# A change to a kernel

A Trainium2 kernel in raw Bass. Each change is traced through the code before it is run; then its result is given, and at the end why.

## The inputs

From the reference program:

~~~python
kernel_name = 'mk_adj_preln_d4_adj_r2_0abb9e'
~~~

The reference program's inputs, by name, type and shape:

~~~text
x: float32 [2048, 128]
adj: float32 [2048, 2048]
L0_gnn_W: float32 [128, 128]
L0_gnn_b: float32 [128]
L1_gnn_W1: float32 [64, 128]
L1_gnn_W2: float32 [64, 64]
L1_gnn_W3: float32 [64, 128]
L1_gnn_U1: float32 [2, 128, 128]
L1_gnn_U2: float32 [2, 128, 128]
L1_gnn_ln_g: float32 [128]
L1_gnn_ln_b: float32 [128]
L2_gnn_W: float32 [128, 128]
L3_gnn_weight: float32 [128, 128]
L3_gnn_bias: float32 [128]
~~~

## The kernel

This version passes the check below. Parts that the changes do not touch are left out, as marked.

~~~python
from contextlib import ExitStack, contextmanager
import numpy as np
import concourse.bass as bass
from concourse import mybir
ALU = mybir.AluOpType
ACT = mybir.ActivationFunctionType
AX = mybir.AxisListType
F32 = mybir.dt.float32
I32 = mybir.dt.int32
U8 = mybir.dt.uint8
P = 128
N = 2048
NT = N // P
DA = 64
BK = 512
G = BK // P
NB = NT // G
# ... lines 18 to 46 left out
class Steps:
    def __init__(self, eng, sem):
        self.eng, self.sem, self.base, self.n = eng, sem, 0, 0
    def put(self, ins):
        ins.then_inc(self.sem, 1)
        self.n += 1
    def wait(self, back=0):
        self.eng.wait_ge(self.sem, self.base + self.n - back)
    def __call__(self, ins):
        self.put(ins)
        self.wait()
# ... lines 58 to 69 left out
def gnn_kernel(nc, x, adj, W0, b0, W1, W2, W3, U1, U2, ln_g, ln_b, L2W, L3W, b3, out):
# ... lines 71 to 77 left out
    with ExitStack() as ctx:
# ... lines 79 to 84 left out
        EA = sb("EA", [P, G, N])
        EB = row[:, 0:G, :]
# ... lines 87 to 118 left out
        M = EA[:, 2, :].rearrange("p (t c) -> p t c", c=P)
        xs = EA[:, 1, 0:BK]
        hs = EA[:, 1, BK:2 * BK]
        U = EA[:, 0, :].rearrange("p (t c) -> p t c", c=P)
# ... lines 123 to 140 left out
        soft, num, den, pa, pb, ahead, seen8, after, f_old = [se[:, m, :] for m in range(9)]
# ... lines 142 to 144 left out
        below = sb("below", [P, 2, G])
# ... lines 146 to 150 left out
        Fv = sb("Fv", [P, G])
# ... lines 152 to 165 left out
        hy = EA[:, 1, 2 * BK:2 * BK + 12 * NT].rearrange("p (m t) -> p m t", t=NT)
        sqj = EA[:, 3, 0:BK].rearrange("p (k c) -> p k c", c=P)
        hm = EA[:, 1, 2 * BK + 12 * NT:2 * BK + 13 * NT].bitcast(I32)
        PS = ctx.enter_context(nc.psum_tensor("PS", [P, 8, BK], F32))
        def bank(b):
            return PS[:, b, :]
# ... lines 172 to 175 left out
        names = """in_x in_small ident_ok expo_ok wt_t wt_ok nat_sum nat_act at_t at_out pw_in pw_out h_ready h_t h_st
# ... lines 177 to 179 left out
            ex_turned exT_ok z_mm z_ok m_mm h2_ok m_st m_t xc_ok xc_t xc_st xc_mm h3_ok h3_t h3_st
            mx_mm mx_sb af_in af_out out_ok bc_dma root_ok z_summed h3_sq mx_sq
            sure_steps ksum_ok mean_mm mean_ok lnz_ok gap_ok guess_steps guess_ok
            cs_ok at_saved un_half un_st un_t un_row un_pr un_z th_ok sum_ok roots_ok fin_sq bias_ok h2_t h2_st hw_mm x2_ok zero_ok
            ln_steps ln_sq ln_var ln_pow ln_root ln_y ln_t ln_ts ln_x ln_x2 h2_act diag_ok"""
        (in_x, in_small, ident_ok, expo_ok, wt_t, wt_ok, nat_sum, nat_act, at_t, at_out, pw_in, pw_out,
# ... lines 186 to 188 left out
         kept_ok, e_turned, e_copied, ex_mm, ex_ok, ex_turned, exT_ok, z_mm, z_ok,
         m_mm, h2_ok, m_st, m_t, xc_ok, xc_t, xc_st, xc_mm, h3_ok, h3_t, h3_st, mx_mm, mx_sb, af_in,
         af_out, out_ok, bc_dma, root_ok, z_summed, h3_sq, mx_sq, sure_steps,
         ksum_ok, mean_mm, mean_ok, lnz_ok, gap_ok, guess_steps, guess_ok,
         cs_ok, at_saved, un_half, un_st, un_t, un_row, un_pr, un_z, th_ok, sum_ok, roots_ok, fin_sq, bias_ok, h2_t, h2_st, hw_mm, x2_ok, zero_ok,
         ln_steps, ln_sq, ln_var, ln_pow, ln_root, ln_y, ln_t, ln_ts, ln_x, ln_x2, h2_act, diag_ok) = [sem(n) for n in names.split()]
        slab_in = [sem(f"slab_in{i}") for i in range(2)]
        nat_in = [sem(f"nat_in{i}") for i in range(G)]
        nat_eb = [sem(f"nat_eb{i}") for i in range(G)]
        x1_dma = [sem(f"x1_dma{i}") for i in range(NB)]
        at_back = [sem(f"at_back{i}") for i in range(NB)]
        out_done = [sem(f"out_done{i}") for i in range(2)]
        one_from = {"pe": (s_mm, h_t, ps_t, xc_mm, mx_mm, h3_t),
                    "act": (h_st, s_out, ps_st, mx_sb), "dve": (ps_row,)}
        def start_at_one(eng, name):
            for s in one_from[name]:
                eng.sem_inc(s, 1)
        BOTH = (0, NB)
        MEANS = P
        LN_ROOTS = 3 * NB + 5
        AHEAD_BLOCKS = NB - 1
        RING = G * AHEAD_BLOCKS
        LN_ORDER = ((0, 0), (1, 0), (0, 1), (1, 1), (2, 0), (2, 1))
        ORDER = (1, 2, 3, 0)
        def natural(t):
            return EA[:, t % G, :] if t < RING else EB[:, t % G, :]
        def natural_in(t):
            return (nat_in[t % G], 16 * (NB + 1 + t // G)) if t < RING else (nat_eb[t % G], 16)
        def turned_at(b, h):
            return bank(h if b < 2 else 4 + h)
        def summed_at(b, h):
            return bank(2 + h if b < 2 else 6 + h)
        def normed_at(b, second):
            return LN_ORDER.index((b, second)) + 1
        def summed_by_act(t):
            return t % (2 * G) == 2 * G - 1
        def row_sum_done(t):
            by_act = sum(summed_by_act(s) for s in range(t + 1))
            return (nat_act, by_act) if summed_by_act(t) else (nat_sum, t + 1 - by_act)
# ... lines 228 to 234 stand in the diff
                 (raw[0:DA, 1, :], W3), (raw[0:DA, 2, 0:DA], W2), (raw[:, 3, :], U1[0]), (raw[:, 4, :], U1[1]),
                 (raw[:, 5, :], U2[0]), (raw[:, 6, :], U2[1]), (raw[:, 7, :], L2W), (raw[:, 8, :], L3W)]
        def blk_tiles(i):
            return bass.ds(i * G, G)
        @block.sync
        def _(sp):
            for s in range(G):
                sp.dma_start(EA[:, s, :], adj_tiles[:, s, :]).then_inc(nat_in[s], 16)
                if s == 0:
                    sp.dma_start(K[:, :, :], x_rows).then_inc(in_x, 16)
            for t in range(G, NT):
                done, count = row_sum_done(t - G)
                sp.wait_ge(at_t, 4 * (t - G + 1))
                sp.wait_ge(done, count)
                sp.dma_start(EA[:, t % G, :], adj_tiles[:, t, :]).then_inc(nat_in[t % G], 16)
            sp.wait_ge(deg_s, 1)
            sp.dma_start(deg_dram, ST[1][0:NT, 0:P]).then_inc(deg_d1, 16)
            sp.wait_ge(deg_d1, 16)
            sp.wait_ge(at_t, 4 * NT)
            sp.dma_start(EA[:, 3, :], deg_dram.rearrange("t p -> (t p)").unsqueeze(0).to_broadcast([P, N]))\
# ... lines 255 to 278 left out
            sp.wait_ge(sum_ok, sums_by(2 * NB - 1, 1) + 2 * (G - 1))
# ... lines 280 to 282 left out
            for t in range(RING):
# ... lines 284 to 287 left out
            for t in range(RING, NT):
                natural_load(t)
            back(5)
            sp.wait_ge(z_ok, 2 * NT)
# ... lines 292 to 302 left out
        def _(pool):
# ... lines 304 to 351 left out
            for i, (b, second) in enumerate(LN_ORDER):
# ... lines 353 to 381 left out
        def _(pe):
# ... lines 383 to 387 left out
            with pe.Fori(0, NB) as i:
                for s in range(G):
                    t = i * G + s
                    pe.wait_ge(nat_in[s], 16 * (i + 1))
                    for b in range(4):
                        pe.wait_ge(at_out, 4 * t + b + 1)
                        for k in range(4):
                            j = 4 * b + k
                            tr = turn(bank(4 + b)[:, k * P:(k + 1) * P], EA[:, s, j * P:(j + 1) * P])
# ... lines 397 to 429 left out
            def unit_sums(u):
# ... lines 431 to 436 left out
                left = hr if p == 0 else Xf
                for j in range(NT):
                    if j % HALF == 0:
                        pe.wait_ge(slab_in[j // HALF], 16 * (u + 1))
                    mm = pe.matmul(bank(6)[:, 2 * P:4 * P], left[:, j, :], slab[:, j, :],
# ... lines 442 to 444 left out
                    if j == 0:
                        for k in range(2):
                            pe.matmul(bank(6)[:, (2 + k) * P:(3 + k) * P], left[:, 2 * c + k, :], ident[:, :],
# ... lines 448 to 504 left out
            def queries(step, g):
# ... lines 506 to 511 left out
                if gi > 2:
                    pe.wait_ge(z_ok, G * (gi - 1 if gi == NB + 1 else gi - 2))
# ... lines 514 to 552 left out
            def unit(step, g, u, early=False):
                pe.wait_ge(mean_ok, NB * step + (2 if early else min(g + 3, NB)))
                if step + g > 0:
                    pe.wait_ge(z_ok, G * (NB * step + g))
                unit_sums(u)
                unit_rows(u)
            def result_turned(step, g, k):
# ... lines 560 to 562 left out
                if c > 0:
                    pe.wait_ge(z_ok, c)
# ... lines 565 to 575 left out
            def attend(step, g, k, between=None):
                gi = NB * step + g
                left = hr if step == 0 else xa_rows
# ... lines 579 to 584 left out
                def turns(b):
# ... lines 586 to 588 left out
                    elif u == 0:
# ... lines 590 to 594 left out
                def mults(b):
# ... lines 596 to 599 left out
                    for n in range(4):
                        j = 4 * b + n
                        mm = pe.matmul(bank(6)[:, 0:P], stg[b % 2][:, n * P:(n + 1) * P], left[:, j, :],
                                       start=(j == 0), stop=(j == NT - 1))
                    mm.then_inc(ex_mm, 1)
                turns(0)
                turns(1)
                if k > 0:
                    result_turned(step, g, k - 1)
                if between:
                    between()
                mults(0)
                if k > 0:
                    projected(step, g, k - 1)
                turns(2)
                mults(1)
                turns(3)
                mults(2)
                mults(3)
                if k == G - 1:
                    result_turned(step, g, k)
                    projected(step, g, k)
            def rows_turned(b, h):
                pe.wait_ge(ln_y, G * (b + 1))
                if b == 1:
                    pe.wait_ge(ln_ts, h + 1)
                for k in range(2):
                    tr = turn(turned_at(b, h)[:, k * P:(k + 1) * P], R[:, G * b + 2 * h + k, :])
                tr.then_inc(ln_t, 1)
            def rows_summed(b, h):
                pe.wait_ge(ln_ts, 2 * b + h + 1)
                if b == 0:
                    pe.wait_ge(late_in, 16)
                    pe.wait_ge(bc_dma, 3 * 16)
                    pe.wait_ge(diag_ok, 1)
                elif b == 1:
                    pe.wait_ge(ln_x2, 2 * (h + 1))
                else:
                    pe.wait_ge(z_ok, NT + RING)
                for k in range(2):
                    to = summed_at(b, h)[:, k * P:(k + 1) * P]
                    pe.matmul(to, ST[0][:, (2 * h + k) * P:(2 * h + k + 1) * P], WT[:, U1T, :], start=True, stop=False)
                    pe.matmul(to, ident[:, :], K[:, G * b + 2 * h + k, :], start=False, stop=False)
                    mm = pe.matmul(to, ident[:, :], BC[:, LNB, :], start=False, stop=True)
                mm.then_inc(ln_x, 1)
            def multiplied(t):
                here, count = natural_in(t)
                pe.wait_ge(here, count)
                if t < RING:
                    pe.wait_ge(h2_act, G * (t // G + 1))
                else:
                    pe.wait_ge(h2_ok, 1)
                for n in range(4):
                    mm = pe.matmul(bank(n), hr[:, t, :], natural(t)[:, n * BK:(n + 1) * BK],
                                   start=(t == 0), stop=(t == NT - 1))
                mm.then_inc(m_mm, 1)
            def blocks_ahead(k):
                if k > 0:
                    rows_summed((k - 1) // 2, (k - 1) % 2)
                rows_turned(k // 2, k % 2)
            def later_keys(n):
                pe.wait_ge(exT_ok, G * (n + 1))
                pe.matmul(bank(n)[0:DA, :], WT[:, W3T, 0:DA], xaT[:, n * BK:(n + 1) * BK],
                          start=True, stop=True).then_inc(k_mm, 1)
            for step in range(STEPS):
                if step == 0:
                    pe.wait_ge(q_out, 1)
                    pe.wait_ge(zero_ok, NB)
                    for n in range(3):
                        pe.wait_ge(k_out, n + 1)
                        logit_part(0, n)
                        if n < 2:
                            logit_part(1, n)
                    hr_turned(3)
                    keys_of(3)
                    pe.wait_ge(k_out, 4)
                    pe.wait_ge(zero_ok, NB + 1)
                    logit_part(0, 3).then_inc(logits_ok, 1)
                    means(0, 0)
                    logit_part(1, 3)
                    pe.wait_ge(mean_ok, 1)
# ... lines 681 to 712 left out
                                blocks_ahead(k)
                        else:
                            if k > 0:
                                logits(step, 1, k)
                            if k < UNITS_IN[NB * step]:
                                unit(step, 0, units_by(NB * step) + k, True)
                    if g < NB - 2:
                        queries(step, g + 2)
                        means(step, g + 2)
                        logits(step, g + 2, 0)
                    gi = NB * step + g
                    for u in range(units_by(gi) + (G if g == 0 else 0), units_by(gi + 1)):
                        unit(step, g, u)
                if step == 0:
                    later_keys(2)
                    pe.wait_ge(q_out, NB + 1)
                    for n in range(3):
                        pe.wait_ge(k_out, NB + n + 1)
                        logit_part(0, n)
                    for k in range(G):
                        attend(0, NB - 1, k)
            rows_summed(1, 1)
            pe.wait_ge(ln_x2, 2 * G)
            for t in range(G):
                multiplied(t)
            for h in range(2):
                rows_turned(2, h)
                rows_summed(2, h)
            for t in range(G, 2 * G + 2):
                multiplied(t)
            for k in range(G):
                attend(1, NB - 1, k)
            def h2_turned(b):
                for k in range(4):
                    tr = turn(bank(4 + b)[:, k * P:(k + 1) * P], hr[:, b * G + k, :])
                tr.then_inc(h2_t, 1)
            pe.wait_ge(z_ok, 2 * NT)
            pe.wait_ge(h2_act, RING)
            for b in range(AHEAD_BLOCKS):
                h2_turned(b)
            for t in range(2 * G + 2, RING):
                multiplied(t)
            pe.wait_ge(h2_ok, 1)
            h2_turned(NB - 1)
            for t in range(RING, NT):
                multiplied(t)
            for n in range(NB):
                pe.wait_ge(m_st, n + 1)
                pe.wait_ge(h2_st, n + 1)
                for k in range(4):
# ... lines 763 to 770 left out
            def combined(i, part):
                q = i % 2
                if part == 0:
# ... lines 774 to 778 left out
                elif part == 1:
# ... lines 780 to 806 left out
            for part in range(3):
                combined(NB - 1, part)
# ... lines 809 to 829 left out
        def _(act):
# ... lines 831 to 840 left out
            for i in range(NB):
                for s in range(G):
                    t = i * G + s
                    if summed_by_act(t):
# ... lines 845 to 848 left out
                        act.activation(row_junk, EA[:, s, :], ACT.Copy, accum_out=nd[:, t:t + 1]).then_inc(done, 1)
# ... lines 850 to 871 left out
            def column_sums(j0, j1):
                for j in range(j0, j1):
                    if j > 1:
                        act.wait_ge(sums, j - 1)
                    act.activation(EA[:, j % 2, :].rearrange("p (u c) -> p u c", c=UNIT), AT[:, :, j, :], ACT.Copy,
# ... lines 877 to 939 left out
            def exponential(step, g, k):
                gi = NB * step + g
                E = EA if g % 2 == 0 else EB
# ... lines 943 to 964 left out
            def sums_below(step, g, m, tiles):
                gi = NB * step + g
                E = EA if g % 2 == 0 else EB
                th = guesses[g % 2][:, 0, :]
                n = sums_by(gi, m)
                act.wait_ge(th_ok, 2 * (gi - gi // NB - 1) + m + 1)
                n += 2 * tiles[0]
                for k in tiles:
                    for f, func in enumerate((ACT.Relu, ACT.Sign)):
                        if n > 1:
                            act.wait_ge(sum_ok, n - 1)
                        act.activation(act_junk[f], E[:, k, :], func, scale=-1.0, bias=th[:, k:k + 1],
                                       accum_out=below[:, f, k:k + 1]).then_inc(sum_ok, 1)
                        n += 1
            def attend(step, g, k, between=None):
                gi = NB * step + g
                def result_out(k):
# ... lines 982 to 987 left out
                    if step == 0:
                        copy(R[:, t, :], bank(7)[:, P:2 * P]).then_inc(z_ok, 1)
                    else:
                        act.activation(R[:, t, :], bank(7)[:, P:2 * P], ACT.Copy, accum_out=rs[:, t:t + 1])\
                           .then_inc(z_ok, 1)
# ... lines 993 to 1016 left out
            def first_norm(b):
                act.wait_ge(z_ok, NT + G * (b + 1))
                if b > 0:
                    act.wait_ge(ln_sq, G * (normed_at(b, 0) - 1))
                squared_rows(b, R)
            def first_scaled(b):
                act.wait_ge(ln_root, normed_at(b, 0))
                for k in range(G):
                    t = b * G + k
                    act.activation(R[:, t, :], R[:, t, :], ACT.Identity, scale=es[:, t:t + 1], bias=ri[:, t:t + 1])\
                       .then_inc(ln_y, 1)
            def turned_out(b, h):
                act.wait_ge(ln_t, 2 * b + h + 1)
                if b > 0:
                    act.wait_ge(ln_x, 2 * (b - 1) + h + 1)
                copy(ST[0][:, 2 * h * P:2 * (h + 1) * P], turned_at(b, h)[:, 0:2 * P]).then_inc(ln_ts, 1)
            def summed_out(b, h):
                act.wait_ge(ln_x, 2 * b + h + 1)
                for k in range(2):
                    t = b * G + 2 * h + k
                    act.activation(K[:, t, :], summed_at(b, h)[:, k * P:(k + 1) * P], ACT.Copy,
                                   accum_out=rs[:, t:t + 1]).then_inc(ln_x2, 1)
            def second_norm(b):
                act.wait_ge(ln_x2, G * (b + 1))
                act.wait_ge(ln_sq, G * (normed_at(b, 1) - 1))
                squared_rows(b, K)
            def second_scaled(b):
                act.wait_ge(ln_root, normed_at(b, 1))
                for k in range(G):
                    t = b * G + k
                    act.activation(hr[:, t, :], K[:, t, :], ACT.Relu, scale=es[:, t:t + 1], bias=ri[:, t:t + 1])\
                       .then_inc(h2_act, 1)
            def blocks_ahead(k):
                if k == 0:
                    first_scaled(0)
                    turned_out(0, 0)
                    first_norm(1)
                elif k == 1:
                    summed_out(0, 0)
                    turned_out(0, 1)
                    first_scaled(1)
                elif k == 2:
                    summed_out(0, 1)
                    turned_out(1, 0)
                    second_norm(0)
                else:
                    summed_out(1, 0)
                    turned_out(1, 1)
                    second_scaled(0)
            for step in range(STEPS):
                if step == 1:
                    keys_of(1, 3)
                for k in range(G):
                    exponential(step, 0, k)
                guess(step, 0)
                queries(step, 1)
                u = sum(UNITS_IN[:NB * step])
                for g in range(NB):
                    last = sum(UNITS_IN[:NB * step + g + 1])
                    more = g < NB - 1
                    def unit_next():
                        nonlocal u
                        if u < last:
                            unit(u)
                            u += 1
                    if more:
                        exponential(step, g + 1, 0)
                    elif step == 0:
                        keys_of(1, 0)
                        keys_of(1, 1)
                        queries(1, 0)
                    if step == 1 and not more:
                        act.wait_ge(un_z, 2 * UNITS)
                        first_norm(0)
                    for k in range(G):
                        if g > 0:
                            attend(step, g - 1, k, (lambda: guess(step, g + 1)) if more and k == G - 1 else None)
                            if step == 1 and not more:
                                blocks_ahead(k)
                        if g == 0 and k > 0:
                            exponential(step, 1, k)
                        if g > 0 and more and k < G - 1:
                            exponential(step, g + 1, k + 1)
                        if g == 0:
                            if k == G - 1:
                                guess(step, 1)
                            unit_next()
# ... lines 1104 to 1110 stand in the diff
                        sums_below(step, g + 1, 1, (2,))
                    while u < last:
                        unit_next()
                if step == 0:
                    keys_of(1, 2)
                else:
                    summed_out(1, 1)
                    second_norm(1)
                    first_norm(2)
                    second_scaled(1)
                    first_scaled(2)
                    for h in range(2):
                        turned_out(2, h)
                        summed_out(2, h)
                    second_norm(2)
                    second_scaled(2)
                for k in range(G):
                    attend(step, NB - 1, k)
            for b in range(NB):
                act.wait_ge(h2_t, b + 1)
                copy(XT[:, b * BK:(b + 1) * BK], bank(4 + b)).then_inc(h2_st, 1)
            for n in range(NB):
                act.wait_ge(m_mm, NT)
                if n > 1:
                    act.wait_ge(m_t, n - 1)
                copy(ST[n % 2][:, :], bank(n)).then_inc(m_st, 1)
            act.wait_ge(m_t, NB)
            for i in range(NB + 1):
                if i > 0:
                    c = i - 1
                    b = ORDER[c]
                    act.wait_ge(h3_t, 1 + c + 1)
                    act.wait_ge(mx_mm, 1 + c)
                    copy(hs, bank(1)).then_inc(h3_st, 1)
                    for k in range(G):
# ... lines 1146 to 1183 left out
        def _(dve):
            v = Steps(dve, dve_steps)
            GP = [P, G, P]
            def tt(o, x0, x1, op):
                return dve.tensor_tensor(o, x0, x1, op)
            def ts(o, x0, s1, op1, s2=None, op2=None):
                return dve.tensor_scalar(o, x0, s1, s2, op1, op2) if op2 is not None else \
                    dve.tensor_scalar(o, x0, s1, None, op1)
            def stt(o, x0, s, op0, x1, op1, **k):
                return dve.scalar_tensor_tensor(out=o, in0=x0, scalar=s, in1=x1, op0=op0, op1=op1, **k)
            def total(o, x0, op=ALU.add):
                return dve.tensor_reduce(o, x0, AX.X, op)
            def squares(c, sq):
                for k in range(G):
                    v.put(stt(sq[:, k, :], c[:, k, :], 1.0, ALU.mult, c[:, k, :], ALU.mult,
                              accum_out=sm[:, 0, k:k + 1]))
                v.wait()
                ts(sm[:, 2, :], sm[:, 0, :], 1.0 / P, ALU.mult, LN_EPS, ALU.add).then_inc(pw_in, 1)
            def scaled(dst, c, count):
                dve.wait_ge(pw_out, count)
                for k in range(G):
                    v.put(ts(dst[:, k, :], c[:, k, :], sm[:, 3, k:k + 1], ALU.mult, 0.0, ALU.max))
                v.wait()
                dve.sem_inc(h_ready, 1)
            start_at_one(dve, "dve")
            v.put(dve.memset(ones[:, :], 1.0))
            v(dve.memset(fl[:, :], 0))
            dve.wait_ge(in_x, 16)
            dve.wait_ge(expo_ok, 2)
            sq_early = XT[:, BK:2 * BK].rearrange("p (k c) -> p k c", c=P)
            for i in range(NB):
                for s in range(G):
                    t = i * G + s
                    if not summed_by_act(t):
                        dve.wait_ge(nat_in[s], 16 * (i + 1))
                        total(nd[:, t:t + 1], EA[:, s, :]).then_inc(nat_sum, 1)
                    if s == 0:
                        dve.wait_ge(h_t, 1 + i)
                        xb = K[:, i * G:(i + 1) * G, :]
                        v(total(sm[:, 0, :], xb))
                        v(ts(sm[:, 1, :], sm[:, 0, :], 1.0 / P, ALU.mult))
                        v(tt(T[:, :, :], xb, over(sm[:, 1, :], GP), ALU.subtract))
                    if s == 1:
                        squares(T, sq_early)
                    if s == 2:
                        scaled(T, T, i + 1)
            for done, count in (row_sum_done(NT - 2), row_sum_done(NT - 1)):
# ... lines 1231 to 1250 left out
            sq_mid = EA[:, 2, 0:BK].rearrange("p (k c) -> p k c", c=P)
            junk0 = EA[:, 2, BK:2 * BK].bitcast(U8).rearrange("p (u c) -> p u c", c=UNIT)
            degrees = EA[:, 3, :].rearrange("p (u c) -> p u c", c=UNIT)
# ... lines 1254 to 1260 left out
            for b in range(NB):
# ... lines 1262 to 1266 left out
                v.wait()
# ... lines 1268 to 1271 left out
                v.wait()
                dve.sem_inc(x1_ok, 1)
                v(ts(sm[:, 1, :], sm[:, 0, :], 1.0 / P, ALU.mult))
                v(tt(T[:, :, :], xb, over(sm[:, 1, :], GP), ALU.subtract))
# ... lines 1276 to 1297 left out
            class Guess:
                def __init__(self, rows_):
                    self.th, self.th_neg, self.fval, self.step_u, self.inv_slope, self.rZ, self.Tt, self.margin, \
# ... lines 1301 to 1307 left out
            def row_maxima(gi):
                for k in range(G):
                    row_max(gi, k, k % 2)
                    if k == 0:
                        logit_mean(gi)
# ... lines 1313 to 1318 left out
            def logit_mean(gi):
                par = gi % 2
                dve.wait_ge(mean_mm, gi + 1)
                ts(mean, PS[:, 6, MEANS + G * par:MEANS + G * par + G], 1.0 / N, ALU.mult).then_inc(mean_ok, 1)
            def guess_gap(gi):
# ... lines 1324 to 1328 left out
                v(tt(gap, lnz, mean, ALU.subtract))
                v(ts(gap, gap, 1e-6, ALU.max, 30.0, ALU.min))
                tt(top_ln, gap, lnz, ALU.add).then_inc(gap_ok, 1)
            def guess_first(gi):
# ... lines 1333 to 1335 left out
                v.put(ts(q.Tt, z, TOP_P, ALU.mult))
# ... lines 1337 to 1342 left out
                v.wait()
                v.put(ts(q.th, q.th, 1.0, ALU.min))
                v.put(tt(q.spare, z, q.Tt, ALU.subtract))
                v.put(tt(q.inv_slope, q.inv_slope, q.rZ, ALU.mult))
                v(ts(q.rZ, q.rZ, -BEND, ALU.mult))
            def bracket(w, gi):
# ... lines 1349 to 1354 left out
                w.put(tt(br[:, 2:4, :], twice(z), twice(guess_of[par].Tt), ALU.subtract))
                w.put(ts(br[:, 4:6, :], twice(guess_of[par].Tt), -1.0, ALU.mult))
# ... lines 1357 to 1364 left out
            class Dyn:
# ... lines 1366 to 1368 left out
                def put(self, ins):
                    ins.then_inc(self.sem, 1)
                    self.n += 1
                def wait(self, back=0):
                    dve.wait_ge(self.sem, self.at + (self.n - back))
                def __call__(self, ins):
                    self.put(ins)
                    self.wait()
# ... lines 1377 to 1400 left out
            def a_round(E, w, gi, window, clips):
                Tt = guess_of[gi % 2].Tt
                for k in range(G):
                    w.put(stt(junks[k], E[:, k, :], t_[:, k:k + 1], ALU.is_ge, E[:, k, :],
                              ALU.mult, accum_out=Fv[:, k:k + 1]))
                w.wait()
                w.put(tt(new[:, 2:4, :], twice(Fv[:, :]), twice(Tt), ALU.subtract))
                w.put(tt(up[:, :], Fv[:, :], Tt, ALU.is_ge))
                w(tt(dn[:, :], Fv[:, :], Tt, ALU.is_lt))
# ... lines 1410 to 1416 left out
                w.put(tt(s_(3), br[:, 3, :], br[:, 4, :], ALU.subtract))
                w.put(stt(s_(2), lo, window / 2, ALU.mult, br[:, 3, :], ALU.add))
                w.put(tt(s_(4), br[:, 6, :], br[:, 1, :], ALU.subtract))
# ... lines 1420 to 1426 left out
            def more_rounds(E, gi, window):
                load_more()
                with dve.While(lambda: dve.snap(more[0])):
                    w = Dyn(round_steps, rounds, 38)
                    a_round(E, w, gi, window, [clip[:, 0:1], clip[:, 1:2]])
                    w.put(tt(s_(5), hi, lo, ALU.subtract))
                    w(ts(clip[:, 0:1], clip[:, 0:1], 1.25, ALU.mult, 0.5, ALU.min))
                    w.put(stt(s_(2), s_(5), 0.5, ALU.mult, lo, ALU.add))
                    w(ts(bi[:, :], clip[:, 0:1], 0.5, ALU.is_ge))
                    w.put(ts(clip[:, 1:2], clip[:, 0:1], -1.0, ALU.mult, 1.0, ALU.add))
                    w(dve.copy_predicated(new[:, 0:6:5, :], bi[:, :].unsqueeze(1).to_broadcast([P, 2, G]),
                                          twice(s_(2))))
                    unfinished(w, window)
                    w.end()
                    load_more()
            def mass_above(E, gi, k):
                v.put(stt(junks[k], E[:, k, :], guess_of[gi % 2].th[:, k:k + 1], ALU.is_ge, E[:, k, :],
                          ALU.mult, accum_out=Fv[:, k:k + 1]))
# ... lines 1445 to 1454 stand in the diff
            def stepped(q, reach, least=-REACH):
                v(ts(q.step_u, q.step_u, reach, ALU.min, least, ALU.max))
                v.put(ts(pa, q.step_u, 2.0, ALU.add))
                v(ts(pb, q.step_u, -1.0, ALU.mult, 2.0, ALU.add))
                v.put(tt(pa, pa, q.th, ALU.mult))
                v(dve.reciprocal(pb, pb))
                v(tt(q.th, pa, pb, ALU.mult))
                v(tt(q.th, q.th, q.th_neg, ALU.min))
            def first_step(q):
                v.put(tt(pa, q.fval, q.rZ, ALU.mult))
                bounded(q)
                v.put(tt(q.step_u, q.fval, q.inv_slope, ALU.mult))
                v(ts(pa, pa, 1.0, ALU.add))
                v(dve.reciprocal(pa, pa))
                v(tt(q.step_u, q.step_u, pa, ALU.mult))
                stepped(q, REACH)
            def remember(q, m):
                v.put(ts(soft, q.th, SOFT[m], ALU.mult))
                v.put(stt(num, q.step_u, -1.0, ALU.mult, q.step_u, ALU.max))
                v.put(dve.tensor_copy(f_old, q.fval))
# ... lines 1475 to 1480 left out
            def next_step(q, m):
                v.put(tt(den, q.fval, f_old, ALU.subtract))
                bounded(q)
                if m == 1:
                    v.put(ts(pb, q.fval, 1.0 - LEAN, ALU.mult))
                v(stt(den, den, -1.0, ALU.mult, den, ALU.max))
                v(tt(den, den, soft, ALU.add))
                if m == 1:
                    v.put(stt(q.fval, q.fval, 1.0 + LEAN, ALU.mult, pb, ALU.max))
                v(dve.reciprocal(den, den))
                if m == 1:
                    v.put(tt(q.fval, q.fval, ahead, ALU.add))
                v(tt(q.inv_slope, num, den, ALU.mult))
                v(tt(q.step_u, q.fval, q.inv_slope, ALU.mult))
                stepped(q, REACH_HI if m == 1 else REACH)
            def third_sum(E, gi, between):
                q = guess_of[gi % 2]
                mass_above(E, gi, 0)
                remember(q, 1)
                mass_above(E, gi, 1)
                v.wait(1)
                weigh(q)
                mass_above(E, gi, 2)
                v.wait(1)
                weighed()
                between()
                mass_above(E, gi, 3)
                v.wait()
                surplus(q)
                next_step(q, 1)
            def first_sums(E, gi, between):
                q = guess_of[gi % 2]
                for k in range(G):
                    mass_above(E, gi, k)
                v.wait()
# ... lines 1516 to 1518 left out
                mass_above(E, gi, 0)
                remember(q, 0)
                mass_above(E, gi, 1)
                v.wait(1)
                weigh(q)
                mass_above(E, gi, 2)
                v.wait(1)
                weighed()
                mass_above(E, gi, 3)
                v.wait()
# ... lines 1529 to 1532 left out
            def scanned(w, L, LS, n, first):
# ... lines 1534 to 1536 left out
                w.wait()
# ... lines 1538 to 1542 left out
            def crossing_checked(q):
                n = WINDOW
                scanned(v, L, LS, n, q.fval)
# ... lines 1546 to 1551 left out
                v.put(ts(s_(4), q.fval, 0.0, ALU.is_ge))
# ... lines 1553 to 1556 left out
            def ties(w):
                for k in range(G):
                    w(stt(tied, cands[k], s4[:, 0, k:k + 1], ALU.is_equal, cands[k], ALU.mult,
                          accum_out=Fv[:, k:k + 1]))
                w(ts(s_(3), s_(0), 1.5, ALU.mult))
                w(tt(fl[:, TIE:TIE + G], Fv[:, :], s_(3), ALU.is_gt))
            def cut(E, Tt):
                for k in range(G):
                    load_more(TIE + k)
                    with dve.If(dve.snap(more[0])):
                        c = Dyn(sure_steps, sures, 8)
                        c(stt(tied, cands[k], s4[:, 0, k:k + 1], ALU.is_equal, cands[k], ALU.mult,
                              accum_out=Fv[:, k:k + 1]))
                        c.put(dve.tensor_tensor_scan(E[:, k, :], tied, tied, 0.0, ALU.add, ALU.max))
                        c(tt(s4[:, 2, k:k + 1], Sk[:, k:k + 1], Tt[:, k:k + 1], ALU.subtract))
                        c(tt(s4[:, 2, k:k + 1], s4[:, 2, k:k + 1], Fv[:, k:k + 1], ALU.subtract))
                        c(tt(s4[:, 3, k:k + 1], s4[:, 0, k:k + 1], s4[:, 2, k:k + 1], ALU.subtract))
# ... lines 1574 to 1577 left out
            def surely(w, E, gi):
# ... lines 1579 to 1584 left out
                w.wait()
# ... lines 1586 to 1588 left out
                w.wait()
                crossing(w, V, CU, TOP)
                masked(w, E)
                w.wait()
                ties(w)
                any_row(w)
            def doubtful():
                v.wait()
# ... lines 1597 to 1605 left out
            def group(E, gi, left):
                q = guess_of[gi % 2]
                nq = guess_of[1 - gi % 2]
                def next_max(k):
                    if left > 0:
                        row_max(gi + 1, k, k % 2)
                if gi in BOTH:
                    def early():
                        logit_mean(gi + 1)
                        next_max(0)
                    first_sums(E, gi, early)
                    third_sum(E, gi, lambda: next_max(1))
                else:
                    third_sum(E, gi, lambda: next_max(1))
                for k in range(G):
                    if gi > 0:
                        dve.wait_ge(e_turned, 4 * (G * (gi - 1) + k + 1))
                    under(v, E, q.th, k, accum_out=Lw[:, k:k + 1])
                    v.wait()
                    if k == G - 1:
                        v.put(tt(q.fval, q.spare, Lw[:, :], ALU.subtract))
                    for s in range(SETS):
                        if s == SETS // 2 and k < 2:
                            next_max(k + 2)
                        if s == SETS // 2 and k == 2 and left > 0:
                            guess_gap(gi + 1)
                        v.put(dve.max(tops[0][:, k, s * TOP:(s + 1) * TOP], cands[k][:, s * N // SETS:(s + 1) * N // SETS]))
# ... lines 1633 to 1640 stand in the diff
                    if m > 0:
                        for k in range(G):
                            v.put(dve.match_replace(tops[m % 2][:, k, :], L[:, k, (m - 1) * TOP:m * TOP],
                                                    tops[(m - 1) % 2][:, k, :], 0.0))
                        v.wait()
# ... lines 1646 to 1655 stand in the diff
                if left > 1:
                    row_max(gi + 2, 0)
                load_more()
                masked(v, E)
                with dve.If(dve.snap(more[0])):
                    v.wait()
                    load_more(UNSURE)
                    with dve.If(dve.snap(more[0])):
                        w = Dyn(sure_steps, sures, 52)
                        surely(w, E, gi)
                        w.settle()
                        w.end()
                    cut(E, q.Tt)
                v.wait()
                v(ts(Sk[:, :], Sk[:, :], 1e-12, ALU.max))
                dve.reciprocal(rS[:, gi % 2, :], Sk[:, :]).then_inc(kept_ok, 1)
# ... lines 1672 to 1681 stand in the diff
                total(ksum[0:DA, :], ksum4[0:DA, :]).then_inc(ksum_ok, 1)
                row_maxima(NB * step)
                guess_gap(NB * step)
                guess_first(NB * step)
                if step == 0:
                    dve.wait_ge(at_saved, 16 * UNITS)
                    dve.wait_ge(ps_mm, NB)
                for g in range(NB):
                    group(EA if g % 2 == 0 else EB, NB * step + g, NB - 1 - g)
            dve.wait_ge(late_in, 16)
            dve.wait_ge(h2_act, RING)
            dve.wait_ge(bc_dma, 3 * 16)
            sq = [ST[q][:, :].rearrange("p (k c) -> p k c", c=P) for q in range(2)]
            def tiles(b):
                return slice(b * G, (b + 1) * G)
            def mean_of():
                v.wait()
                v(ts(sm[:, 1, :], sm[:, 0, :], 1.0 / P, ALU.mult))
            def squared(x0, scratch, q):
# ... lines 1701 to 1703 left out
                v.wait()
                v(ts(sm[:, 2 + 2 * q, :], sm[:, 0, :], 1.0 / P, ALU.mult, LN_EPS, ALU.add))
                dve.sem_inc(pw_in, 1)
            def norm_b(b):
                v(tt(K[:, tiles(b), :], K[:, tiles(b), :], BC[:, LNB, :].unsqueeze(1).to_broadcast(GP), ALU.add))
                dve.wait_ge(z_ok, 2 * NT)
                v(ts(sm[:, 1, :], rs[:, tiles(b)], 1.0 / P, ALU.mult))
                Rb = R[:, tiles(b), :]
                v(tt(Rb, Rb, over(sm[:, 1, :], GP), ALU.subtract))
                squared(Rb, sq[0], 0)
            def norm_c(b):
# ... lines 1715 to 1717 left out
                v.wait()
# ... lines 1719 to 1722 left out
                v(tt(hr[:, tiles(b), :], K[:, tiles(b), :], over(sm[:, 1, :], GP), ALU.subtract))
                squared(hr[:, tiles(b), :], sq[1], 1)
            def norm_d(b):
# ... lines 1726 to 1728 left out
                v.wait()
# ... lines 1730 to 1752 left out
            for i in range(NB):
# ... lines 1754 to 1765 left out
                v(tt(h3[:, :, :], K[:, tiles(b), :], over(sm[:, 1, :], GP), ALU.subtract))
# ... lines 1767 to 1770 left out
                v.wait()
# ... lines 1772 to 1779 left out
            def artanh(outs, between):
# ... lines 1781 to 1789 left out
                v(tt(h_(8), h_(8), h_(9), ALU.subtract))
# ... lines 1791 to 1809 left out
            v.wait()
# ... lines 1811 to 1825 left out
            v.wait()
# ... lines 1827 to 1843 left out
            for b in range(NB):
# ... lines 1845 to 1848 left out
                v.wait()
                dve.sem_inc(y_ok, 1)
            v.wait()
            for b in range(NB):
# ... lines 1853 to 1862 left out
                v.wait()
# ... lines 1864 to 1879 left out
                v.wait()
# ... lines 1881 to 1898 left out
~~~

## The check

Each version is built for the chip and then run in the instruction-level simulator with its race detector on. The run must end, and the outputs must be finite and agree with the reference within bounds. A version can fail by a data race, a semaphore race, a deadlock, NaN or inf, wrong values, a read of memory that it has not written, or a refusal by the build. The simulator fills memory that was never written with NaN and refuses most reads of bytes that still belong to an earlier tile. The race detector takes semaphore waits and drains, with what follows from them, as order. Queue order serves between TensorE's matmuls and transposes, except in the row-tile case below; on another engine it does not order a compute instruction's write after an earlier compute instruction's read, whatever the distance. It also counts as data races, when nothing orders them, two engines on one PSUM bank and 32-partition quadrant, reads included; two matmuls from different row tiles of one tiling mode into one bank and quadrant; and two Pool instructions in which different Q7 cores both read or both write the same 16 partitions, the cores being counted from each operand's start partition. A wait on an engine's compute instruction covers its earlier compute instructions. Most reads of SBUF or PSUM bytes last written under another tensor's name are refused, padding included.

## Change 1, to the kernel above

~~~diff
--- before.py
+++ after.py
@@ -228,7 +228,7 @@
         def half(gi, k):
             return 4 * (k % 2) if gi in BOTH else 0
         def sums_by(gi, m=0):
-            return 2 * ((2 * G - 1) * (gi - gi // NB - 1) + G * m)
+            return 2 * (G - 1) * (2 * (gi - gi // NB - 1) + m)
         block = ctx.enter_context(nc.Block())
         raw = hr
         small = [(W0s, W0), (BC[:, B0, :], b0.unsqueeze(0).to_broadcast([P, P])), (raw[0:DA, 0, :], W1),
@@ -1104,7 +1104,7 @@
                     if g < NB - 2:
                         queries(step, g + 2)
                     if more:
-                        sums_below(step, g + 1, 0, (0, 1, 2, 3))
+                        sums_below(step, g + 1, 0, (0, 1, 2))
                         unit_next()
                         sums_below(step, g + 1, 1, (0, 1))
                         unit_next()
@@ -1445,10 +1445,15 @@
             def surplus(q):
                 v(tt(q.fval, Fv[:, :], q.Tt, ALU.subtract))
             def surplus_below(q, gi, m):
-                dve.wait_ge(sum_ok, sums_by(gi, m) + 2 * (G - m))
+                dve.wait_ge(sum_ok, sums_by(gi, m) + 2 * (G - 1))
                 v.put(stt(pa, below[:, 1, :], float(N), ALU.add, q.th, ALU.mult))
                 v(tt(pb, below[:, 0, :], q.spare, ALU.add))
                 v(stt(q.fval, pa, -0.5, ALU.mult, pb, ALU.add))
+            def last_tile(q, gi):
+                mass_above(EA if gi % 2 == 0 else EB, gi, G - 1)
+                v.wait()
+            def last_surplus(q):
+                v(tt(q.fval[:, G - 1:G], Fv[:, G - 1:G], q.Tt[:, G - 1:G], ALU.subtract))
             def bounded(q):
                 v(tt(is_neg[:, :], q.fval, q.margin, ALU.is_lt))
                 v.put(dve.copy_predicated(q.th_neg, is_neg[:, :], q.th))
@@ -1633,8 +1638,6 @@
                     if k == 2 and left > 0:
                         guess_first(gi + 1)
                         dve.sem_inc(th_ok, 1)
-                if left > 1:
-                    logit_mean(gi + 2)
                 v.wait()
                 v.put(total(seen8, tops[0][:, :, TOP - 1:SETS * TOP:TOP], ALU.max))
                 for m in range(WINDOW // TOP):
@@ -1646,10 +1649,14 @@
                     for k in range(G):
                         v.put(dve.max(L[:, k, m * TOP:(m + 1) * TOP], tops[m % 2][:, k, :]))
                     v.wait()
+                if left > 1:
+                    logit_mean(gi + 2)
                 crossing_checked(q)
                 doubtful()
                 if left > 0:
+                    last_tile(nq, gi + 1)
                     surplus_below(nq, gi + 1, 0)
+                    last_surplus(nq)
                     first_step(nq)
                     dve.sem_inc(th_ok, 1)
                     remember(nq, 0)
@@ -1672,10 +1679,9 @@
                 if left > 0:
                     v(tt(pa, soft, nq.inv_slope, ALU.mult))
                     v(tt(num, num, pa, ALU.add))
-                    mass_above(EB if gi % 2 == 0 else EA, gi + 1, G - 1)
-                    v.wait()
+                    last_tile(nq, gi + 1)
                     surplus_below(nq, gi + 1, 1)
-                    v(tt(nq.fval[:, G - 1:G], Fv[:, G - 1:G], nq.Tt[:, G - 1:G], ALU.subtract))
+                    last_surplus(nq)
                     next_step(nq, 0)
             for step in range(STEPS):
                 dve.wait_ge(k_out, 4 * (step + 1))
~~~

### Trace

1. The hunks, in order.
 - `sums_by`: from 2·(7x + 4m) to 6·(2x + m), with x = gi − gi//NB − 1. It feeds the `sum_ok` thresholds on SP, ACT and DVE.
 - ACT call: the m=0 pass covers tiles (0,1,2), no longer (0,1,2,3). It touches `below` and `sum_ok`.
 - `surplus_below`: the wait becomes base + 6 for both passes. New helpers `last_tile` (E tile 3, `junks[3]`, `Fv[:,3]`) and `last_surplus` (`q.fval[:,3]`).
 - `logit_mean(gi + 2)` moves from before the top-8 window to after it (PSUM bank 6, `mean`, `mean_ok`).
 - The m=0 step gains `last_tile` before and `last_surplus` after `surplus_below`.
 - The m=1 step uses the helpers in place of the same lines.

2. Count of `sum_ok`. `sums_below` runs for group gi = 1,2,3,5,6,7, giving x = 0,1,2,3,4,5. Each tile yields two increments (Relu, Sign). The m=0 pass gives 6, and the m=1 passes (0,1) and (2,) give 4 + 2 = 6.
 - Group 1: base 0 for m=0, ending at 6. `sums_by(1,1)` = 6, ending at 12.
 - Group 5: x=3, base 36, three finished groups of 12 = 36.
 - Group 7: x=5, m=1 base 66, ending at 72. SP waits `sums_by(7,1) + 2*(G-1)` = 72, and the total is 6·12 = 72.

 The counts close.

3. ACT's own waits. For group 1, m=1, tile 2: n = 6 + `2 * tiles[0]` = 10, so it waits `sum_ok` ≥ 9. Ten instructions have incremented by then. Tile 0 of m=1 begins at n=6 and waits for 5. Each threshold is one less than what was issued, so the two `act_junk` buffers keep their two-instruction distance.

4. `th_ok`: the thresholds are 2x + m + 1. DVE increments once after `guess_first` and once after `first_step`, so two per group. This is unchanged. ACT's first pass needs the first increment, and DVE's `surplus_below(…,0)` then waits for 6 increments that ACT produces after it. No cycle appears.

5. Does the new `last_tile(nq, gi + 1)` at m=0 read E tile 3 before it is ready? Before the change, DVE first touched that tile after a `sum_ok` wait that covered ACT work on tile 3. Now the read precedes the wait. Other order exists: `guess_first(gi + 1)` ran earlier in this group and uses `z` and `q.th`; `z` comes from ACT's `exponential(step, g + 1, k)` for k = 0..3, and `q.th` rests on ACT's `guess` after them. Its wait lines (1333-1335) are left out. However, group 0 runs `guess_first` and then `first_sums`, which reads all four E tiles with no `sum_ok` wait, as printed. The same order serves here, and a wait on a later ACT instruction covers the exponentials. No race can be shown from the printed lines.

6. `nq.th` in `last_tile`: `guess_first` ends with `v(ts(q.rZ, …))`, a wait on every counted step so far, `q.th` included. Closed.

7. `Fv[:,3]` in the new place. The earlier readers are `ties`, whose steps go through `w(...)` with a wait each, provided `doubtful` (partly left out) uses it. Later, `surely` and `cut` recompute `Fv` before reading it: `c(stt(tied, … accum_out=Fv[:, k:k + 1]))`. `last_surplus` reads column 3 after `v.wait()` in `last_tile` and before those blocks. Closed.

8. `junks[3]` is now written before `masked` and `cut`, while `cands[3]` may still be needed by `cut`. Whether `junks` shares bytes with `cands` is in left-out lines, so no fault is claimed here.

9. Moved `logit_mean(gi + 2)`. It waits `mean_mm` ≥ gi + 3 and reads bank 6 means columns. Between the old and new places stand only DVE steps and their own waits. PE's `unit` waits for `mean_ok` a little longer, and none of the crossed DVE lines waits for PE. `guess_gap(gi + 1)` has already consumed the previous `mean`, with `v(tt(gap, lnz, mean, …))`. No deadlock and no overwrite.

10. What does `surplus_below` read? `v.put(stt(pa, below[:, 1, :], float(N), ALU.add, q.th, ALU.mult))` and `v(tt(pb, below[:, 0, :], q.spare, ALU.add))` take all G = 4 columns of both rows. The printed writer of `below` is `accum_out=below[:, f, k:k + 1]` in `sums_below`.
 - Before: the first call, m=0 for group 1, had k = 0..3, so column 3 was written. The m=1 call read column 3 stale but written.
 - After: the m=0 tuple is (0,1,2), and m=1 has (0,1) and (2,). Column 3 of `below[:,0,:]` and `below[:,1,:]` is written in no pass of any group.

11. Could another line fill column 3? `below = sb("below", [P, 2, G])` is its own tensor. The printed start-up memsets on DVE are of `ones` and `fl` only. The old m=0 pass itself wrote the column, so the passing code needed no other initialisation. No printed line or added diff line writes it.

12. Does overwriting save it? At group 0, m=0: `pa[:,3]` and `pb[:,3]` become NaN from the NaN fill, and `q.fval[:,3]` becomes NaN. Then `last_surplus` overwrites `q.fval[:,3]` from `Fv`, and `first_step` rewrites `pa`. The final values are thus probably unharmed. The read of eight never-written bytes per partition still happens on every schedule, at the first `surplus_below`, before any later use. `last_surplus` comes after the read and cannot undo it.

13. Write hazards of `last_surplus`: it writes `q.fval[:,3]` after `v(stt(q.fval, …))`, a waited step. The operands are [P,1] fp32 slices in SBUF, legal for the Vector engine. Closed.

14. Weighing: counts, thresholds and the moved mean hold. The possible sharing of `junks` is undecided and matters only later. The certain fault met first is the full-width read of `below` whose fourth column no longer has a writer. The forecast is a read of never-written memory, which may surface as NaN on the way. A pass would need an unseen initialisation, or a checker indifferent to a value that is thrown away.

Verdict before the run: it reads memory that it has not written, or goes out of bounds (chance of passing: 13 in 100).

### Result

The version read memory that it had not written, or went out of bounds.

~~~text
RuntimeError: Attempt to read data for sbuf tensor below (id: 36) accessed memory that's partially uninitialized
~~~

## Trying a fix

Step 10 found it: tensor `below` is partially uninitialized because column 3 lost its writer. `surplus_below` has to read only the three columns that ACT fills. Narrowing beats a memset, since `last_surplus` supplies column 3 of `q.fval` in both passes.

~~~diff
--- before.py
+++ after.py
@@ -1447,7 +1447,8 @@
             def surplus_below(q, gi, m):
                 dve.wait_ge(sum_ok, sums_by(gi, m) + 2 * (G - 1))
-                v.put(stt(pa, below[:, 1, :], float(N), ALU.add, q.th, ALU.mult))
-                v(tt(pb, below[:, 0, :], q.spare, ALU.add))
-                v(stt(q.fval, pa, -0.5, ALU.mult, pb, ALU.add))
+                m3 = slice(0, G - 1)
+                v.put(stt(pa[:, m3], below[:, 1, m3], float(N), ALU.add, q.th[:, m3], ALU.mult))
+                v(tt(pb[:, m3], below[:, 0, m3], q.spare[:, m3], ALU.add))
+                v(stt(q.fval[:, m3], pa[:, m3], -0.5, ALU.mult, pb[:, m3], ALU.add))
             def last_tile(q, gi):
                 mass_above(EA if gi % 2 == 0 else EB, gi, G - 1)
~~~

The three instructions now touch columns 0 to 2, all written before the `sum_ok` wait passes, and `last_surplus` fills column 3 before `first_step` or `next_step` reads `q.fval`. `first_step` rewrites `pa` whole. Counts and space stay the same. Remaining risks are the earlier read of E tile 3 and bytes that `junks[3]` may share with `cands[3]`, both resting on left-out lines. A pass is likely. Chance of passing: 85 in 100.

The patched version passed the check.

The run confirms that the narrowed reads cure the fault: columns 0 to 2 have a writer in each pass, and column 3 comes from `last_surplus`. It gives up no part of the change and adds no wait. The early E tile 3 read and the `junks[3]` sharing, left by the forecast to left-out lines, showed no fault here; the patched version was not run on a chip.

## Why change 1 failed

The deciding rule, no read of never-written memory, comes from the check. Before the change ACT's m=0 pass wrote the fourth column in each group for which `sums_below` runs, and the m=1 call of `surplus_below` reread that stale value. By the code, a chip would not be harmed (not run): the operations go column by column, `last_surplus` replaces the affected value before use, and `pa` and `pb` are rewritten before they are read again.

The trace in hindsight. The forecast was right; step 10 decided it, with 11 and 12.

Step 3 says "Ten instructions have incremented by then". Ten are issued by then; the wait secures only nine.

Step 7 says "The earlier readers are `ties`". `surplus(q)` in `third_sum` also reads `Fv`; it runs under `v(...)`, so its wait closes that read.

Step 12 says `q.fval[:,3]` "becomes NaN". In this run the refused read stopped the simulation first.

Steps 5 (order before the tile 3 read), 7 (`doubtful`) and 8 (`junks` against `cands`) rested on left-out lines. The patched version keeps these parts and the moved `logit_mean` of step 9, and it passed with the race detector on; that supports them together, but no run tested one alone. The counts in step 2 hold on recounting.

To carry over. When a loop that fills a buffer column by column is shortened, list every reader that takes the dropped column and check that the column still has an earlier writer or that the reader is narrowed to leave it out, even if the value computed from it is overwritten later.
